# A change to a kernel

A Trainium2 kernel in raw Bass. Each change is traced through the code before it is run; then its result is given, and at the end why.

## The kernel

This version passes the check below. Parts that the changes do not touch are left out, as marked.

~~~python
import numpy as np
import concourse.bass as bass
from concourse import mybir
from concourse.alu_op_type import AluOpType as ALU
ACT = mybir.ActivationFunctionType
F32 = mybir.dt.float32
U32 = mybir.dt.uint32
I32 = mybir.dt.int32
F32R = mybir.dt.float32r
AX = mybir.AxisListType
P = 128
LN_EPS = 1e-5
MASKED = -3.0e38
class SbufMap:
    def __init__(self, nc):
        self.nc = nc
        self.at = -(-nc.sbuf_base // 32) * 32
    def region(self, nbytes):
        start, self.at = self.at, self.at + -(-nbytes // 32) * 32
        assert self.at <= self.nc.sbuf_usable_end, self.at
        return start
    def tensor(self, name, shape, dtype=F32):
        return self.inside([self.region(4 * int(np.prod(shape[1:]))), None], name, shape, dtype)
    def inside(self, cursor, name, shape, dtype=F32):
        nbytes = -(-4 * int(np.prod(shape[1:])) // 32) * 32
        t = self.nc.alloc_sbuf_tensor_at(name, shape, dtype, offset=cursor[0])
        cursor[0] += nbytes
        assert cursor[1] is None or cursor[0] <= cursor[1], name
        return t
def build(nc, x, ctxT, wqT, wkvT, woT, gateT, guT, dnT, sguT, sdnT, out):
    NB, SQ, H = x.shape
    L = ctxT.shape[0]
    C = H // P
    HD = 32
    NH = H // HD
    R = P // HD
    E = guT.shape[0]
    F = dnT.shape[1]
    FS = sdnT.shape[0]
    T = NB * SQ
    TOPK = 2
# ... lines 42 to 110 stand in the diff
    rowsum = sb("rowsum", [SQ, R, C])
    rrow = sb("rrow", [SQ, R, C])
    bn1, mv1, var1, rstd1 = (sb(n, [SQ, NB, k]) for n, k in (("bn1", 6), ("mv1", 2), ("var1", 1), ("rstd1", 1)))
    bn2, mv2, var2, rstd2 = (sb(n, [SQ, NB, k]) for n, k in (("bn2", 6), ("mv2", 2), ("var2", 1), ("rstd2", 1)))
    minus_half = sb("minus_half", [SQ, 1])
    sb = lambda name, shape, dtype=F32: m.inside(keep, name, shape, dtype)
    tri = sb("tri", [SQ, SQ])
    ones = sb("ones", [SQ, P])
# ... lines 119 to 122 left out
    rt = lambda name: sb(name, [SQ, NB, E])
# ... lines 124 to 127 left out
    picked = sb("picked", [SQ, NB + 1, E])
    before = sb("before", [SQ, NB + 1, E])
    count = sb("count", [P, E])
# ... lines 131 to 139 left out
    eid_f = sb("eid_f", [1, NT])
    eid = m.inside(small, "eid", [1, NT], I32)
    bank = [nc.alloc_psum_tensor(f"bank{i}", [P, 512], F32) for i in range(8)]
    S = bank[0:4]
    A, B, CC, D = bank[4:8]
# ... lines 145 to 158 stand in the diff
    def chunked(b, n=H):
        return b[0:SQ, 0:n]
    def wait_alone(eng, sem, value):
        eng.wait_ge(sem, value)
        eng.nop(nofuse=True)
    with nc.Block() as block:
        @block.sync
        def _(sp):
            sp.dma_start(ctx[:, :, :], ctxT[:, :, 0:SQ]).then_inc(s["ctx"], 16)
            sp.dma_start(xres[:, 0, :], x[0]).then_inc(s["x0"], 16)
            sp.dma_start(w_kv[:, :], wkvT).then_inc(s["wkv"], 16)
            sp.dma_start(xres[:, 1:NB, :], x[1:NB].rearrange("b q d -> q b d")).then_inc(s["xrest"], 16)
# ... lines 171 to 180 stand in the diff
                k2 = F // P * P
                at = w_dn[:, e * DN:(e + 1) * DN].rearrange("p (k d) -> p k d", d=H)
# ... lines 183 to 202 stand in the diff
                sp.dma_start(ys_dram[bass.ds(i * P, P), :], y_sb[:, :]).then_inc(s["yst"], 16)
            load_x(0)
            for i in (1, 2):
                sp.wait_ge(s["Tx"], i)
                load_x(i)
            with sp.Fori(3, NT) as i:
                sp.wait_ge(s["Tx"], i)
                load_x(i)
                sp.wait_ge(s["ey"], i - 2)
                store_y(i - 3)
            for i in range(NT - 3, NT):
                sp.wait_ge(s["ey"], i + 1)
                store_y(i)
            for b in range(NB):
                sp.wait_ge(s["fin"], b + 1)
                sp.dma_start(out[b], xres[:, b, :]).then_inc(s["out"], 16)
            sp.wait_ge(s["out"], 16 * NB)
        @block.gpsimd
        def _(pool):
# ... lines 222 to 235 left out
            def rstd(n, stats, var, rs, mv, own_sem, done):
# ... lines 237 to 239 left out
                pool.tensor_tensor(rs[:, n, :], var[:, n, :], minus_half[:, :], ALU.pow).then_inc(s[done], 1)
            for n in range(NB):
                rstd(n, "st1", var1, rstd1, mv1, "rs1a", "rs1b")
            pool.wait_ge(s["wo"], 16)
            pool.tensor_copy(w_o2[0][:, :, :], w_o[:, :, :]).then_inc(s["wo_hi"], 1)
            pool.wait_ge(s["wo_hi"], 1)
            pool.tensor_tensor(w_o2[1][:, :, :], w_o[:, :, :], w_o2[0][:, :, :].bitcast(F32), ALU.subtract)\
                .then_inc(s["wo_lo"], 1)
# ... lines 248 to 256 left out
            own(pool.iota(thresh[:, :, :], [[0, E], [P, T // P]], base=0, channel_multiplier=0,
                          allow_small_or_imprecise_dtypes=True))
            own(pool.iota(tile_no[:, :, :], [[1, NT], [0, E]], base=0, channel_multiplier=0,
                          allow_small_or_imprecise_dtypes=True))
# ... lines 261 to 276 stand in the diff
                last = w_dn[0:w, bass.ds(e * DN + 2 * H, H)]
                if not first:
                    pool.wait_ge(s["edn"], len(FK) * i)
# ... lines 280 to 282 left out
                    .then_inc(s["dn_lo2"], 1)
                wait_alone(pool, s["dn_hi"], 2 * (i + 1))
                pool.tensor_tensor(dn2[1][:, 1, :], w_dn[:, bass.ds(e * DN + H, H)], dn2[0][:, 1, :].bitcast(F32),
# ... lines 286 to 293 stand in the diff
            pool.wait_ge(s["pad"], 2)
            dn_parts(0, first=True)
            with pool.Fori(1, NT) as i:
                dn_parts(i)
            pool.wait_ge(s["yst"], 16 * NT)
            for b in range(NB):
                for k in range(TOPK):
                    pool.indirect_dma_start(
                        out=y_tok[:, b, k, :], out_offset=None, in_=ys_dram[:, :],
                        in_offset=bass.IndirectOffsetOnAxis(ap=slot_i[:, k, b:b + 1], axis=0)).then_inc(s_gat[b], 16)
        @block.tensor
        def _(pe):
            def transposes(dst, src):
                for c in range(C):
                    ins = pe.transpose(dst[:, c * SQ:(c + 1) * SQ], src[:, c * P:(c + 1) * P], ident[0:SQ, 0:SQ])
                return ins
            def product(dst, terms, start=True, stop=True):
                passes = [(a[i], b[j]) for a, b in terms for i, j in ((1, 0), (0, 1), (0, 0))]
                for n, (a, b) in enumerate(passes):
                    ins = pe.matmul(dst, a, b, start=start and n == 0, stop=stop and n == len(passes) - 1)
                return ins
            def both(pair, *at):
                return tuple(t[at] for t in pair)
            every = slice(None)
            def t1(n, bank_):
                pe.wait_ge(s["xn"], n + 1)
                transposes(bank_, xn[n % 2]).then_inc(s["T1"], 1)
# ... lines 321 to 323 left out
            def k_proj(k, j, bank_):
                product(bank_[:, 0:W], [(both(w_kv2, every, slice(j * P, (j + 1) * P)),
                                         both(ctx2, every, slice(k * BLK, (k + 1) * BLK), every))]).then_inc(s["K"], 1)
# ... lines 327 to 329 left out
            def out_proj(n, first, last):
                pe.wait_ge(s["oT_hi"], n + 1)
                pe.wait_ge(s["oT_lo"], n + 1)
                ins = product(D[0:SQ, :], [(both(oT, every, c, every), both(w_o2, every, c, every))
                                           for c in range(first, last)], first == 0, last == C)
                if last == C:
# ... lines 336 to 342 stand in the diff
                pe.wait_ge(s["KT"], C * (k + 1))
                for c in range(C):
                    for r in range(R):
                        rows = slice(HD * r, HD * (r + 1))
                        ins = pe.matmul(S[r][0:SQ, c * SQ:(c + 1) * SQ], qT[k][rows, c, cols], kT[k][rows, c, cols],
                                        start=True, stop=True)
                        if c == C - 1:
                            ins.then_inc(s["S"], 1)
# ... lines 351 to 363 left out
            for n in range(BLK, NB):
                pe.wait_ge(s["QT"], n - BLK + 1)
                t1(n, bank[n])
            pe.wait_ge(s["xnT_hi"], BLK + 1)
            pe.wait_ge(s["xnT_lo"], BLK + 1)
# ... lines 369 to 371 left out
            def fill(j):
                q_proj(1, j, D)
                k_proj(1, j, CC)
            fill(0)
            for b in range(NB):
# ... lines 377 to 384 stand in the diff
                        pe.wait_ge(s["x1"], b - 1)
                    pe.wait_ge(s["KT"], C + b + 1)
                    if b >= 1:
# ... lines 388 to 399 stand in the diff
                        ins = pe.transpose((A, B)[r % 2][0:SQ, c * SQ:(c + 1) * SQ], prob[r][:, c, :],
                                           ident[0:SQ, 0:SQ])
                    ins.then_inc(s["PT"], 1)
                    if b >= 1 and r == 1:
                        pe.wait_ge(s["QT"], C * NBLK if b >= C - 1 else C + b + 2)
                        if b >= 2:
                            pe.wait_ge(s["x1"], b - 1)
                        if b == 1:
                            pe.wait_ge(s["wo_hi"], 1)
                            pe.wait_ge(s["wo_lo"], 1)
# ... lines 410 to 412 left out
                pe.wait_ge(s["KT"], C * NBLK if b >= C - 1 else C + b + 2)
                for h in range(NH):
                    r, c = h % R, h // R
                    if c == 0:
                        pe.wait_ge(s["probT"], R * b + r + 1)
                    ins = pe.matmul(CC[HD * r:HD * (r + 1), c * SQ:(c + 1) * SQ], v_sb[:, h * HD:(h + 1) * HD],
                                    probT[r][:, c, :], start=True, stop=True)
                ins.then_inc(s["O"], 1)
                if b + 1 < NB:
                    v_proj(b + 1)
# ... lines 423 to 470 stand in the diff
                for c in range(C):
                    pe.wait_ge(s["gu_hi"], C * i + c + 1)
                    pe.wait_ge(s["gu_lo"], C * i + c + 1)
                    for n, (x_, w_) in enumerate(((0, 1), (0, 0), (1, 0))):
                        for dst, f0 in ((S[0], 0), (S[1], F)):
                            ins = pe.matmul(dst[:, 0:F], xsT[x_][:, c, :], gu2[w_][:, c, f0:f0 + F],
                                            start=c == 0 and n == 0, stop=c == C - 1 and n == 2)
                    ins.then_inc(s["eg"], 1)
            def t_x(i):
                pe.wait_ge(s["xin"], 16 * i + 16)
                for c in range(C):
                    ins = pe.transpose(S[2][:, c * P:(c + 1) * P], xs_in[:, c * P:(c + 1) * P], ident[:, :])
                ins.then_inc(s["Tx"], 1)
            def down(i):
                pe.wait_ge(s["aT_hi"], i + 1)
                pe.wait_ge(s["aT_lo"], i + 1)
                for j in range(len(FK)):
# ... lines 488 to 492 left out
                    product(A[:, :], [(both(actT_e, every, j, every), both(dn2, every, j, every))],
                            j == 0, j == len(FK) - 1).then_inc(s["edn"], 1)
            def t_act(i):
                pe.wait_ge(s["eact"], i + 1)
# ... lines 497 to 506 stand in the diff
            gate_up(1)
            t_x(2)
            down(0)
            t_act(1)
            with pe.Fori(2, NT - 1) as i:
# ... lines 512 to 517 left out
            pe.wait_ge(s["ey"], NT - 2)
            down(NT - 2)
            t_act(NT - 1)
            pe.wait_ge(s["ey"], NT - 1)
            down(NT - 1)
        @block.scalar
        def _(act):
            def copy_out(dst, src, sem):
                act.activation(dst, src, ACT.Copy).then_inc(s[sem], 1)
            def as_chunks(b, w=SQ, p=P):
                return b[0:p, 0:C * w].rearrange("p (c q) -> p c q", c=C)
            def hi(dst, src, sem):
                copy_out(dst, src, sem)
            def put_xnT(n, bank_):
                act.wait_ge(s["T1"], n + 1)
                at = n % BLK * SQ
# ... lines 534 to 537 left out
            def put_kT(k, j, bank_):
                act.wait_ge(s["K"], C * k + j + 1)
                copy_out(kT[k][:, j, :], bank_[:, 0:W], "KT")
            def put_v(n):
                act.wait_ge(s["V"], n + 1)
# ... lines 543 to 549 stand in the diff
                    act.wait_ge(s["PT"], R * (b - 1) + r + 1)
                for c in range(C):
                    ins = act.activation(prob[r][:, c, :], score[r][:, c, :], ACT.Exp, bias=negmax[:, r, c:c + 1],
                                         accum_out=rowsum[:, r, c:c + 1])
                ins.then_inc(s["exp"], 1)
            def put_pT(b, r):
                act.wait_ge(s["PT"], R * b + r + 1)
                copy_out(probT[r][:, :, :], as_chunks((A, B)[r % 2], p=SQ), "probT")
            act.wait_ge(s["ctx"], 16)
            hi(ctx2[0][:, :, :], ctx[:, :, :], "ctx_hi")
            act.wait_ge(s["wkv"], 16)
# ... lines 561 to 563 left out
            act.wait_ge(s["wq"], 16)
# ... lines 565 to 574 left out
            put_kT(1, 0, CC)
            for b in range(NB):
                if 1 <= b + 1 < C:
                    put_qT(1, b + 1, D)
# ... lines 579 to 584 stand in the diff
                    if b + 1 < NB:
                        exps(b + 1, r // 2)
                act.wait_ge(s["O"], b + 1)
                hi(oT[0][:, :, :], as_chunks(CC), "oT_hi")
                if b + 1 < NB:
# ... lines 590 to 607 stand in the diff
            def expert(i):
                return act.value_load(eid[0:1, bass.ds(i, 1)], min_val=0, max_val=E - 1)
            def gu_hi(e, i, c, first=False):
# ... lines 611 to 613 left out
            def dn_hi(e, i, first=False):
                for j in range(2):
                    if not first:
                        act.wait_ge(s["edn"], len(FK) * (i - 1) + j + 1)
                    hi(dn2[0][:, j, :], w_dn[:, bass.ds(e * DN + j * H, H)], "dn_hi")
            def silu(i):
                act.wait_ge(s["eg"], C * (i + 1))
                act.activation(silu_e[:, :], S[0][:, 0:F], ACT.Silu).then_inc(s["esil"], 1)
            def put_y(i, wait=True):
                act.wait_ge(s["edn"], len(FK) * (i + 1))
# ... lines 624 to 629 left out
            def step(i, first=False, second=False):
# ... lines 631 to 635 left out
                gu_hi(e_next, i + 1, C - 1)
                dn_hi(e, i, first=first)
# ... lines 638 to 649 stand in the diff
                step(i)
            silu(NT - 1)
            dn_hi(expert(NT - 1), NT - 1)
            put_y(NT - 2)
# ... lines 654 to 656 left out
        def _(dve):
            def stats(n, bn, mv, own_sem, done):
                dve.bn_stats(bn[:, n, :], xres[:, n, :]).then_inc(s[own_sem], 1)
                dve.wait_ge(s[own_sem], n + 1)
# ... lines 661 to 667 stand in the diff
                hi_, lo_ = (t[at] for t in parts)
                dve.tensor_tensor(lo_, src, hi_.bitcast(F32), ALU.subtract).then_inc(s[sem], 1)
            def as_chunks(b, w=SQ):
                return b[:, 0:C * w].rearrange("p (c q) -> p c q", c=C)
            def stats1(n):
                stats(n, bn1, mv1, "bs1", "st1")
# ... lines 674 to 680 stand in the diff
            def add_attention(n):
                dve.wait_ge(s["op"], n + 1)
                dve.tensor_tensor(xres[:, n, :], xres[:, n, :], D[0:SQ, :], ALU.add).then_inc(s["x1"], 1)
# ... lines 684 to 693 stand in the diff
                                         in0=S[r][0:SQ, 0:C * SQ], scalar=SCALE,
                                         in1=mask[:, :, :].rearrange("p c k -> p (c k)"),
                                         op0=ALU.mult, op1=ALU.add).then_inc(s["ms"], 1)
                dve.wait_ge(s["ms"], R * b + r + 1)
                dve.tensor_reduce(negmax[:, r, :], score[r][:, :, :], AX.X, ALU.max, negate=True)\
                   .then_inc(s["mask"], 1)
            def normalised(b, r):
                dve.wait_ge(s["exp"], R * b + r + 1)
                dve.reciprocal(rrow[:, r, :], rowsum[:, r, :]).then_inc(s["rr"], 1)
                dve.wait_ge(s["rr"], R * b + r + 1)
# ... lines 704 to 706 left out
            whole = slice(None)
            dve.wait_ge(s["x0"], 16)
            stats1(0)
            dve.wait_ge(s["ctx"], 16)
            lo(ctx2, ctx[:, :, :], "ctx_hi", 1, "ctx_lo", (whole, whole, whole))
            apply1(0)
            dve.wait_ge(s["wkv"], 16)
# ... lines 714 to 742 left out
            for r in range(R):
                normalised(0, r)
            for b in range(NB):
# ... lines 746 to 751 stand in the diff
                    normalised(b + 1, 0)
                    normalised(b + 1, 1)
                if b >= 1:
                    apply2(b - 1)
                lo(oT, as_chunks(CC), "oT_hi", b + 1, "oT_lo", (whole, whole, whole))
                if b + 1 < NB:
# ... lines 758 to 773 stand in the diff
                ins.then_inc(s["rtc"], 1)
                dve.wait_ge(s["rtc"], cnt[0])
            def over_e(v):
                return v.unsqueeze(2).to_broadcast([SQ, NB, E])
            def pick(p, top, first, oh):
                link(dve.tensor_reduce(top, p[:, :, :], AX.X, ALU.max))
                link(dve.tensor_tensor(eq[:, :, :], p[:, :, :], over_e(top), ALU.is_equal))
# ... lines 781 to 790 stand in the diff
            link(dve.tensor_reduce(lsum[:, :], pexp[:, :, :], AX.X, ALU.add))
            link(dve.reciprocal(lrec[:, :], lsum[:, :]))
            link(dve.tensor_tensor(prb[:, :, :], pexp[:, :, :], over_e(lrec[:, :]), ALU.mult))
# ... lines 794 to 797 left out
            link(dve.tensor_tensor(picked[:, 0:NB, :], oh1[:, :, :], oh2[:, :, :], ALU.add))
            for b in range(NB):
                last = dve.tensor_tensor(before[:, b + 1, :], before[:, b, :], picked[:, b, :], ALU.add)
# ... lines 801 to 809 stand in the diff
            link(dve.tensor_tensor(tilesb[:, :, :], tiles[:, :].unsqueeze(1).to_broadcast([P, E, E]),
# ... lines 811 to 817 stand in the diff
            with nc.allow_low_precision(reason="slots are whole numbers under 2^24, exact in both types"):
                dve.tensor_reduce(slot_i[:, 0, :], slot1[:, :, :], AX.X, ALU.add).then_inc(s["pos"], 1)
                dve.tensor_reduce(slot_i[:, 1, :], slot2[:, :, :], AX.X, ALU.add).then_inc(s["pos"], 1)
            link(dve.tensor_tensor(started[:, :, :], tile_no[:, :, :], base[0:1, :].unsqueeze(1).to_broadcast([1, NT, E]),
# ... lines 822 to 829 stand in the diff
                return dve.value_load(eid[0:1, bass.ds(i, 1)], min_val=0, max_val=E - 1)
            def gu_lo(e, i, c):
                lo(gu2, w_gu[:, bass.ds(e * GU + c * 2 * F, 2 * F)], "gu_hi", C * i + c + 1, "gu_lo", (whole, c, whole))
            def dn_lo(e, i):
                lo(dn2, w_dn[:, bass.ds(e * DN, H)], "dn_hi", 2 * i + 1, "dn_lo", (whole, 0, whole))
            def expert_act(i):
                dve.wait_ge(s["esil"], i + 1)
                dve.tensor_tensor(act_e[:, 0:F], S[1][:, 0:F], silu_e[:, :], ALU.mult).then_inc(s["eact"], 1)
# ... lines 838 to 892 left out
~~~

## The check

Each version is built for the chip and then run in the instruction-level simulator with its race detector on. The run must end, and the outputs must be finite and agree with the reference within bounds. A version can fail by a data race, a semaphore race, a deadlock, NaN or inf, wrong values, a read of memory that it has not written, or a refusal by the build. The simulator fills memory that was never written with NaN and refuses most reads of bytes that still belong to an earlier tile.

## Change 1, to the kernel above

~~~diff
--- before.py
+++ after.py
@@ -42,69 +42,80 @@
     NT = (TOPK * T + E * (P - 1)) // P
     FK = [(k, min(P, F - k)) for k in range(0, F, P)]
     FSK = [(k, min(P, FS - k)) for k in range(0, FS, P)]
-    NQ = 4
-    TQ = T // NQ
-    BQ = NB // NQ
+    NJ = len(FSK)
     SCALE = float(np.float32(1.0) / np.sqrt(np.float32(HD)))
-    assert L == P and NT == 21 and NB == 8 and R == 4 and TQ == BQ * SQ
+    assert L == P and NT == 21 and NB == 8 and R == 4
     m = SbufMap(nc)
     GU, DN = C * 2 * F, len(FK) * H
     w_exp_at = m.region(4 * E * (GU + DN))
     w_gu = nc.alloc_sbuf_tensor_at("w_gu", [P, E * GU], F32, offset=w_exp_at)
     w_dn = nc.alloc_sbuf_tensor_at("w_dn", [P, E * DN], F32, offset=w_exp_at + 4 * E * GU)
-    w_shared_at = m.region(4 * (C * 2 * FS + len(FSK) * H))
-    shared = [w_shared_at, m.at]
-    w_sgu = m.inside(shared, "w_sgu", [P, C, 2 * FS])
-    att2 = list(shared)
-    w_sdn = m.inside(shared, "w_sdn", [P, len(FSK), H])
+    shared_at = m.region(4 * 2 * (C * 2 * F + len(FK) * H))
+    shared_end = m.at
     xres = m.tensor("xres", [SQ, NB, H])
-    x2nT_at = m.region(4 * C * T)
-    x2nT = nc.alloc_sbuf_tensor_at("x2nT", [P, C, T], F32, offset=x2nT_at)
+    x2T_at = m.region(4 * C * T)
     ident = m.tensor("ident", [P, P])
-    w_gate = m.tensor("w_gate", [P, C, E])
     small = [m.at, nc.sbuf_usable_end]
+    def loaded_and_split(cursor, name, shape):
+        at = cursor[0]
+        raw = m.inside(cursor, name, shape)
+        lo = nc.alloc_sbuf_tensor_at(name + "_lo", shape, F32R, offset=at)
+        return raw, (m.inside(cursor, name + "_hi", shape, F32R), lo)
+    w_gate, w_gate2 = loaded_and_split(small, "w_gate", [P, C, E])
     BLK = 4
     NBLK = NB // BLK
     W = BLK * SQ
-    att = [w_exp_at, w_shared_at]
-    def loaded_and_split(name, shape):
-        at = att[0]
-        raw = m.inside(att, name, shape)
-        lo = nc.alloc_sbuf_tensor_at(name + "_lo", shape, F32R, offset=at)
-        return raw, (m.inside(att, name + "_hi", shape, F32R), lo)
-    w_q, w_q2 = loaded_and_split("w_q", [P, C, H])
-    w_kv, w_kv2 = loaded_and_split("w_kv", [P, 2 * H])
-    w_o, w_o2 = loaded_and_split("w_o", [P, C, H])
-    ctx, ctx2 = loaded_and_split("ctx", [P, NB, SQ])
+    sh = [shared_at, shared_end]
+    w_sg, w_sg2 = zip(*(loaded_and_split(sh, f"w_sg{i}", [P, C, 2 * P]) for i in range(2)))
+    sg_end = sh[0]
+    act_at = shared_end - 2 * 4 * 2 * H - 3 * 4 * W
+    act_s, act_s2, silu_s = [None] * NBLK, [None] * NBLK, [None] * NBLK
+    act0_at = small[0]
+    for t, cursor in enumerate((small, [act_at, shared_end])):
+        act_s[t], act_s2[t] = loaded_and_split(cursor, f"act_s{t}", [P, W])
+        silu_s[t] = m.inside(cursor, f"silu_s{t}", [P, W])
+    sh = [shared_end - 2 * 4 * 2 * H, shared_end]
+    w_sd, w_sd2 = zip(*(loaded_and_split(sh, f"w_sd{i}", [P, H]) for i in range(2)))
+    lgT = m.inside(small, "lgT", [E, T])
+    att = [w_exp_at, shared_at]
+    wq_at = att[1] - 2 * 4 * C * H
+    w_q, w_q2 = loaded_and_split([wq_at, att[1]], "w_q", [P, C, H])
+    w_kv, w_kv2 = loaded_and_split(att, "w_kv", [P, 2 * H])
+    w_o, w_o2 = loaded_and_split(att, "w_o", [P, C, H])
+    ctx, ctx2 = loaded_and_split(att, "ctx", [P, NB, SQ])
     mask = m.inside(att, "mask", [SQ, C, SQ])
     xn = [m.inside(att, f"xn{i}", [SQ, H]) for i in range(2)]
     xnT = (m.inside(att, "xnT_hi", [P, C, W], F32R), m.inside(att, "xnT_lo", [P, C, W], F32R))
     qT = [m.inside(att, f"qT{i}", [P, C, W]) for i in range(NBLK)]
     kT = [m.inside(att, f"kT{i}", [P, C, W]) for i in range(NBLK)]
     v_sb = m.inside(att, "v_sb", [SQ, H])
-    score = [m.inside(att2, f"score{r}", [SQ, C, SQ]) for r in range(R)]
+    score_at = [sg_end, shared_end - 2 * 4 * 2 * H]
+    score = [m.inside(score_at, f"score{r}", [SQ, C, SQ]) for r in range(R)]
     prob = [m.inside(att, f"prob{r}", [SQ, C, SQ]) for r in range(R)]
     probT = [m.inside(att, f"probT{r}", [SQ, C, SQ]) for r in range(R)]
-    oT = (m.inside(att2, "oT_hi", [P, C, SQ], F32R), m.inside(att2, "oT_lo", [P, C, SQ], F32R))
-    keep = [att[0], w_shared_at]
+    oT = tuple(nc.alloc_sbuf_tensor_at(f"oT_{part}", [P, C, SQ], F32R, offset=at)
+               for part, at in (("hi", act0_at), ("lo", act0_at + 4 * W)))
+    x2T = (nc.alloc_sbuf_tensor_at("x2T_hi", [P, C, T], F32R, offset=x2T_at),
+           nc.alloc_sbuf_tensor_at("x2T_lo", [P, C, T], F32R, offset=wq_at))
+    keep = [att[0], wq_at]
     keep_from = keep[0]
-    x2n = m.inside(keep, "x2n", [SQ, H])
-    x2n_all = m.inside(keep, "x2n_all", [SQ, NB, H])
-    loop = [x2nT_at, x2nT_at + 4 * C * T]
+    x2n = m.inside(keep, "x2n", [SQ, NB, H])
+    dn_end = [w_exp_at + 4 * (E * GU + (e + 1) * DN) for e in range(E)]
+    n_early = sum(end <= keep_from for end in dn_end)
+    n_late = sum(end > wq_at for end in dn_end)
+    loop = [x2T_at, x2T_at + 4 * C * T]
     pair = lambda cursor, name, shape: tuple(m.inside(cursor, f"{name}_{part}", shape, F32R) for part in ("hi", "lo"))
     xsT = pair(loop, "xsT", [P, C, P])
     silu_e = m.inside(loop, "silu_e", [P, F])
     act_e = m.inside(loop, "act_e", [P, len(FK) * P])
     actT_e = pair(loop, "actT_e", [P, len(FK), P])
     y_sb = m.inside(loop, "y_sb", [P, H])
-    parts = [w_shared_at, w_shared_at + 4 * (C * 2 * FS + len(FSK) * H)]
+    parts = [shared_at, shared_end]
     gu2 = pair(parts, "gu", [P, C, 2 * F])
     dn2 = pair(parts, "dn", [P, len(FK), H])
-    gath = [w_shared_at, m.at]
+    gath = [shared_at, shared_end]
     y_tok = m.inside(gath, "y_tok", [SQ, NB, TOPK, H])
     sb = lambda name, shape, dtype=F32: m.inside(small, name, shape, dtype)
-    silu_s = [sb(f"silu_s{i}", [P, TQ]) for i in range(2)]
-    actT_s = sb("actT_s", [P, len(FSK), TQ])
     xs_in = sb("xs_in", [P, H])
     zeros = xs_in
     negmax = sb("negmax", [SQ, R, C])
@@ -145,14 +156,14 @@
     xs_dram = nc.dram_tensor("xs_dram", [NT * P, H], F32, kind="Internal")
     ys_dram = nc.dram_tensor("ys_dram", [NT * P, H], F32, kind="Internal")
     names = (
-        "x0 xrest wq wkv wo wgate ctx sgu sdnw we "
+        "x0 xrest wq wkv wo wgate ctx wsg wsd we we_late "
         "const zt sel zero "
-        "ctx_hi ctx_lo wkv_hi wkv_lo wq_hi wq_lo wo_hi wo_lo "
+        "ctx_hi ctx_lo wkv_hi wkv_lo wq_hi wq_lo wo_hi wo_lo wg_hi wg_lo wsg_hi wsg_lo wsd_hi wsd_lo "
         "bs1 st1 rs1a rs1b xn T1 xnT_hi xnT_lo Q QT K KT V Vs "
         "S ms mask exp rr prob PT probT O oT_hi oT_lo "
-        "op x1 bs2 st2 rs2a rs2b x2n cp T2 x2T "
-        "lg rt rtc lexp trip rank pos scat "
-        "sg ssil sact sdn sres "
+        "op x1 bs2 st2 rs2a rs2b x2n T2 x2T_hi x2T_lo "
+        "lgT lgs lg rt rtc lexp trip rank pos scat "
+        "sg ssil sact sact_hi sact_lo sdn sres "
         "pad pad_act xin Tx xs_hi xs_lo gu_hi gu_lo dn_hi dn_hi2 dn_lo dn_lo2 eg esil eact Ta aT_hi aT_lo edn ey yst fin out").split()
     s = {n: nc.alloc_semaphore(f"s_{n}") for n in names}
     s_gat = [nc.alloc_semaphore(f"s_gat{b}") for b in range(NB)]
@@ -171,10 +182,20 @@
             sp.dma_start(w_q[:, :, :], wqT.rearrange("(c p) d -> p c d", p=P)).then_inc(s["wq"], 16)
             sp.dma_start(w_o[:, :, :], woT.rearrange("(c p) d -> p c d", p=P)).then_inc(s["wo"], 16)
             sp.dma_start(w_gate[:, :, :], gateT).then_inc(s["wgate"], 16)
+            def load_sg(j):
+                k, w = FSK[j]
+                for n in range(2):
+                    sp.dma_start(w_sg[j % 2][:, :, n * w:(n + 1) * w], sguT[:, :, n * FS + k:n * FS + k + w])\
+                        .then_inc(s["wsg"], 16)
+            def load_sd(j):
+                k, w = FSK[j]
+                sp.dma_start(w_sd[j % 2][0:w, :], sdnT[k:k + w, :]).then_inc(s["wsd"], 16)
+            for j in range(2):
+                load_sg(j)
+                load_sd(j)
             sp.wait_ge(s["zt"], 1)
             sp.dma_start(xs_dram[:, :].rearrange("(n p) d -> p n d", p=P),
                          zeros[:, :].unsqueeze(1).to_broadcast([P, NT, H])).then_inc(s["zero"], 16)
-            sp.dma_start(w_sgu[:, :, :], sguT).then_inc(s["sgu"], 16)
             def load_gu(e, sem):
                 sp.dma_start(w_gu[:, e * GU:(e + 1) * GU], guT[e].rearrange("p c f -> p (c f)")).then_inc(sem, 16)
             def load_dn(e, sem):
@@ -183,20 +204,36 @@
                 sp.dma_start(at[:, 0:k2 // P, :],
                              dnT[e, 0:k2, :].rearrange("(k p) d -> p k d", p=P)).then_inc(sem, 16)
                 sp.dma_start(at[0:F - k2, k2 // P, :], dnT[e, k2:F, :]).then_inc(sem, 16)
-            n_early = sum(w_exp_at + 4 * (E * GU + (e + 1) * DN) <= keep_from for e in range(E))
             sp.wait_ge(s["op"], NB)
-            whole = FS // P * P
-            sp.dma_start(w_sdn[:, 0:whole // P, :],
-                         sdnT[0:whole, :].rearrange("(k p) d -> p k d", p=P)).then_inc(s["sdnw"], 16)
-            sp.dma_start(w_sdn[0:FS - whole, whole // P, :], sdnT[whole:FS, :]).then_inc(s["sdnw"], 16)
-            for e in range(E):
+            def next_sg(j):
+                sp.wait_ge(s["sg"], NBLK * (j - 1))
+                load_sg(j)
+            def next_sd(j):
+                sp.wait_ge(s["sdn"], NB * (j - 1))
+                load_sd(j)
+            for e in range(0, 2):
+                load_gu(e, s["we"])
+            next_sg(2)
+            for e in range(2, 5):
+                load_gu(e, s["we"])
+            next_sg(3)
+            next_sd(2)
+            for e in range(5, E):
                 load_gu(e, s["we"])
             for e in range(n_early):
                 load_dn(e, s["we"])
+            next_sg(4)
+            next_sd(3)
+            next_sg(5)
+            next_sd(4)
             sp.wait_ge(s["pos"], 3)
             sp.wait_ge(s["scat"], 16 * TOPK * NB)
-            for e in range(n_early, E):
+            for e in range(n_early, E - n_late):
                 load_dn(e, s["we"])
+            next_sd(5)
+            sp.wait_ge(s["sg"], NBLK * NJ)
+            for e in range(E - n_late, E):
+                load_dn(e, s["we_late"])
             def load_x(i):
                 sp.dma_start(xs_in[:, :], xs_dram[bass.ds(i * P, P), :]).then_inc(s["xin"], 16)
             def store_y(i):
@@ -261,16 +298,14 @@
             pool.memset(before[:, 0:1, :], 0.0).then_inc(s["const"], 1)
             for n in range(NB):
                 rstd(n, "st2", var2, rstd2, mv2, "rs2a", "rs2b")
-                pool.wait_ge(s["x2n"], n + 1)
-                pool.tensor_copy(x2n_all[:, n, :], x2n[:, :]).then_inc(s["cp"], 1)
             pool.wait_ge(s["zero"], 16)
-            pool.wait_ge(s["cp"], NB)
+            pool.wait_ge(s["x2n"], NB)
             pool.wait_ge(s["pos"], 2)
             for b in range(NB):
                 for k in range(TOPK):
                     pool.indirect_dma_start(
                         out=xs_dram[:, :], out_offset=bass.IndirectOffsetOnAxis(ap=slot_i[:, k, b:b + 1], axis=0),
-                        in_=x2n_all[:, b, :], in_offset=None).then_inc(s["scat"], 16)
+                        in_=x2n[:, b, :], in_offset=None).then_inc(s["scat"], 16)
             def dn_parts(i, first=False):
                 e = pool.value_load(eid[0:1, bass.ds(i, 1)], min_val=0, max_val=E - 1)
                 w = FK[-1][1]
@@ -286,8 +321,9 @@
                                    ALU.subtract).then_inc(s["dn_lo2"], 1)
             assert len(FK) == 3
             pool.wait_ge(s["pos"], 3)
-            pool.wait_ge(s["we"], 16 * 3 * E)
-            pool.wait_ge(s["sdn"], NB)
+            pool.wait_ge(s["we"], 16 * (3 * E - 2 * n_late))
+            pool.wait_ge(s["we_late"], 16 * 2 * n_late)
+            pool.wait_ge(s["sdn"], NB * NJ)
             rest = FK[-1][1]
             for t in (dn2[0], dn2[1]):
                 pool.memset(t[rest:P, len(FK) - 1, :].bitcast(F32), 0.0).then_inc(s["pad"], 1)
@@ -336,7 +372,9 @@
                     ins.then_inc(s["op"], 1)
             def t2(n):
                 pe.wait_ge(s["x2n"], n + 1)
-                transposes(B, x2n).then_inc(s["T2"], 1)
+                for c in range(C):
+                    ins = pe.transpose(B[:, c * SQ:(c + 1) * SQ], x2n[:, n, c * P:(c + 1) * P], ident[0:SQ, 0:SQ])
+                ins.then_inc(s["T2"], 1)
             def scores(b):
                 k, cols = b // BLK, slice(b % BLK * SQ, (b % BLK + 1) * SQ)
                 pe.wait_ge(s["QT"], C * (k + 1))
@@ -377,8 +415,6 @@
                 if b + 1 < NB:
                     pe.wait_ge(s["mask"], R * (b + 1))
                     scores(b + 1)
-                if b >= 2:
-                    t2(b - 2)
                 if 1 <= b + 1 < C:
                     pe.wait_ge(s["QT"], C + b + 1)
                     if b >= 2:
@@ -388,12 +424,15 @@
                         pe.wait_ge(s["oT_hi"], b)
                         pe.wait_ge(s["oT_lo"], b)
                     fill(b + 1)
+                if b >= 2:
+                    t2(b - 2)
                 for r in range(R):
                     pe.wait_ge(s["prob"], R * b + r + 1)
                     if r == 0:
                         pe.wait_ge(s["Vs"], b + 1)
                     if r == 1 and b >= 2:
-                        pe.wait_ge(s["x2T"], b - 1)
+                        pe.wait_ge(s["x2T_hi"], b - 1)
+                        pe.wait_ge(s["x2T_lo"], b - 1)
                     if r >= 2:
                         pe.wait_ge(s["probT"], R * b + r - 1)
                     for c in range(C):
@@ -423,48 +462,79 @@
             t2(NB - 2)
             pe.wait_ge(s["x1"], NB - 1)
             out_proj(NB - 1, 0, C)
-            def shared_block(q):
-                for j, (k, w) in enumerate(FSK):
-                    n = len(FSK) * q + j
-                    G, U = S[j % 2], S[2 + j % 2]
-                    if j >= 2:
-                        wait_alone(pe, s["sact"], n - 1)
-                    for dst, f0 in ((G, k), (U, FS + k)):
-                        for c in range(C):
-                            ins = pe.matmul(dst[0:w, 0:TQ], w_sgu[:, c, f0:f0 + w], x2nT[:, c, bass.ds(q * TQ, TQ)],
-                                            start=c == 0, stop=c == C - 1)
-                    ins.then_inc(s["sg"], 1)
-                pe.wait_ge(s["sdnw"], 32)
-                for t in range(BQ):
-                    dst = (A, D)[t]
-                    for j, (k, w) in enumerate(FSK):
-                        if t == 0:
-                            pe.wait_ge(s["sact"], len(FSK) * q + j + 1)
-                        ins = pe.matmul(dst[0:SQ, :], actT_s[0:w, j, t * SQ:(t + 1) * SQ], w_sdn[0:w, j, :],
-                                        start=j == 0, stop=j == len(FSK) - 1)
-                    ins.then_inc(s["sdn"], 1)
-            pe.wait_ge(s["sgu"], 16)
+            def shared_gu(j, t):
+                k, w = FSK[j]
+                n = NBLK * j + t
+                dst = (S[2 * t], S[2 * t + 1])
+                if t == 0:
+                    pe.wait_ge(s["wsg_hi"], j + 1)
+                    pe.wait_ge(s["wsg_lo"], j + 1)
+                if j >= 1:
+                    pe.wait_ge(s["sact"], n - NBLK + 1)
+                cols = slice(t * W, (t + 1) * W)
+                for f0 in range(0, 2 * w, P):
+                    ins = product(dst[f0 // P][:, 0:W], [(both(w_sg2[j % 2], every, c, slice(f0, f0 + P)),
+                                                          both(x2T, every, c, cols)) for c in range(C)])
+                ins.then_inc(s["sg"], 1)
+            out_bank = (B, CC, D, A)
+            def shared_down(j, t):
+                k, w = FSK[j]
+                pe.wait_ge(s["wsd_hi"], j + 1)
+                pe.wait_ge(s["wsd_lo"], j + 1)
+                pe.wait_ge(s["sact_hi"], NBLK * j + t + 1)
+                pe.wait_ge(s["sact_lo"], NBLK * j + t + 1)
+                for i in range(BLK):
+                    n = NB * j + t * BLK + i
+                    if n >= BLK:
+                        pe.wait_ge(s["sres"], n - BLK + 1)
+                    if n == BLK - 1:
+                        pe.wait_ge(s["rt"], 1)
+                    if n == NB + BLK - 1:
+                        pe.wait_ge(s["pos"], 2)
+                    product(out_bank[i][0:SQ, :], [(both(act_s2[t], slice(0, w), slice(i * SQ, (i + 1) * SQ)),
+                                                    both(w_sd2[j % 2], slice(0, w), every))]).then_inc(s["sdn"], 1)
+            def logits(t):
+                product((CC, D)[t][0:E, 0:W], [(both(w_gate2, every, c, every), both(x2T, every, c, slice(t * W, (t + 1) * W)))
+                                               for c in range(C)]).then_inc(s["lgT"], 1)
             pe.wait_ge(s["mask"], R * NB)
-            pe.wait_ge(s["x2T"], NB - 1)
+            shared_gu(0, 0)
+            pe.wait_ge(s["x2T_hi"], NB - 1)
+            pe.wait_ge(s["x2T_lo"], NB - 1)
+            t2(NB - 1)
+            pe.wait_ge(s["oT_lo"], NB)
+            pe.wait_ge(s["wg_hi"], 1)
+            pe.wait_ge(s["wg_lo"], 1)
+            logits(0)
+            pe.wait_ge(s["x2T_hi"], NB)
+            pe.wait_ge(s["x2T_lo"], NB)
+            shared_gu(0, 1)
             pe.wait_ge(s["x1"], NB)
-            t2(NB - 1)
-            shared_block(0)
-            pe.wait_ge(s["x2T"], NB)
-            pe.wait_ge(s["wgate"], 16)
+            logits(1)
+            shared_gu(1, 0)
+            pe.wait_ge(s["lgs"], NBLK)
             for b in range(NB):
-                for c in range(C):
-                    ins = pe.matmul(B[0:SQ, b * E:(b + 1) * E], x2nT[:, c, b * SQ:(b + 1) * SQ], w_gate[:, c, :],
-                                    start=c == 0, stop=c == C - 1)
+                ins = pe.transpose(A[0:SQ, b * E:(b + 1) * E], lgT[:, b * SQ:(b + 1) * SQ], ident[0:E, 0:E])
             ins.then_inc(s["lg"], 1)
-            pe.wait_ge(s["sres"], BQ)
-            shared_block(1)
+            shared_down(0, 0)
+            shared_gu(1, 1)
+            shared_down(0, 1)
+            shared_gu(2, 0)
             pe.wait_ge(s["trip"], 1)
-            pe.matmul(B[0:SQ, 0:NB * E], tri[:, :], picked[:, 0:NB, :], start=True, stop=False)
-            pe.matmul(B[0:SQ, 0:NB * E], ones[:, 0:SQ], before[:, 0:NB, :], start=False, stop=True).then_inc(s["rank"], 1)
-            pe.matmul(CC[:, 0:E], ones[:, :], before[:, NB, :], start=True, stop=True).then_inc(s["rank"], 1)
-            with pe.Fori(2, NQ) as q:
-                pe.wait_ge(s["sres"], BQ * q)
-                shared_block(q)
+            pe.wait_ge(s["sres"], NB)
+            pe.matmul(A[0:SQ, 0:NB * E], tri[:, :], picked[:, 0:NB, :], start=True, stop=False)
+            pe.matmul(A[0:SQ, 0:NB * E], ones[:, 0:SQ], before[:, 0:NB, :], start=False, stop=True).then_inc(s["rank"], 1)
+            pe.matmul(A[:, NB * E:(NB + 1) * E], ones[:, :], before[:, NB, :], start=True, stop=True)\
+                .then_inc(s["rank"], 1)
+            shared_down(1, 0)
+            shared_gu(2, 1)
+            shared_down(1, 1)
+            for j in range(3, NJ):
+                shared_gu(j, 0)
+                shared_down(j - 1, 0)
+                shared_gu(j, 1)
+                shared_down(j - 1, 1)
+            shared_down(NJ - 1, 0)
+            shared_down(NJ - 1, 1)
             def gate_up(i):
                 pe.wait_ge(s["xs_hi"], i + 1)
                 pe.wait_ge(s["xs_lo"], i + 1)
@@ -497,10 +567,10 @@
                 for j in range(len(FK)):
                     ins = pe.transpose(S[3][:, j * P:(j + 1) * P], act_e[:, j * P:(j + 1) * P], ident[:, :])
                 ins.then_inc(s["Ta"], 1)
-            pe.wait_ge(s["sres"], NB)
             t_x(0)
             gate_up(0)
             t_x(1)
+            pe.wait_ge(s["sres"], NB * NJ)
             pe.wait_ge(s["pad"], 2)
             pe.wait_ge(s["pad_act"], 1)
             t_act(0)
@@ -543,7 +613,15 @@
                 copy_out(v_sb[:, :], A[0:SQ, :], "Vs")
             def put_x2T(n):
                 act.wait_ge(s["T2"], n + 1)
-                copy_out(x2nT[:, :, n * SQ:(n + 1) * SQ], as_chunks(B), "x2T")
+                hi(x2T[0][:, :, n * SQ:(n + 1) * SQ], as_chunks(B), "x2T_hi")
+            def sg_hi(j):
+                act.wait_ge(s["wsg"], 32 * (j + 1))
+                w2 = 2 * FSK[j][1]
+                hi(w_sg2[j % 2][0][:, :, 0:w2], w_sg[j % 2][:, :, 0:w2], "wsg_hi")
+            def sd_hi(j):
+                act.wait_ge(s["wsd"], 16 * (j + 1))
+                w = FSK[j][1]
+                hi(w_sd2[j % 2][0][0:w, :], w_sd[j % 2][0:w, :], "wsd_hi")
             def exps(b, r):
                 act.wait_ge(s["mask"], R * b + r + 1)
                 if b >= 1:
@@ -579,6 +657,12 @@
                     put_kT(1, b + 1, CC)
                 if b >= 2:
                     put_x2T(b - 2)
+                if b < 2:
+                    sg_hi(b)
+                    sd_hi(b)
+                if b == 2:
+                    act.wait_ge(s["wgate"], 16)
+                    hi(w_gate2[0][:, :, :], w_gate[:, :, :], "wg_hi")
                 for r in range(0, R, 2):
                     put_pT(b, r)
                     put_pT(b, r + 1)
@@ -590,18 +674,38 @@
                     put_v(b + 1)
                     exps(b + 1, 2)
                     exps(b + 1, 3)
-            def shared_silu(q):
-                for j, (k, w) in enumerate(FSK):
-                    act.wait_ge(s["sg"], len(FSK) * q + j + 1)
-                    act.activation(silu_s[j % 2][0:w, :], S[j % 2][0:w, 0:TQ], ACT.Silu).then_inc(s["ssil"], 1)
+            def shared_act(j, t):
+                w = FSK[j][1]
+                n = NBLK * j + t
+                act.wait_ge(s["sg"], n + 1)
+                act.activation(silu_s[t][0:w, :], S[2 * t][0:w, 0:W], ACT.Silu).then_inc(s["ssil"], 1)
+                if j >= 1:
+                    act.wait_ge(s["sdn"], NB * (j - 1) + BLK * (t + 1))
+                act.wait_ge(s["sact"], n + 1)
+                hi(act_s2[t][0][0:w, :], act_s[t][0:w, :], "sact_hi")
+            def put_logits(t):
+                act.wait_ge(s["lgT"], t + 1)
+                copy_out(lgT[:, t * W:(t + 1) * W], (CC, D)[t][0:E, 0:W], "lgs")
             put_x2T(NB - 2)
+            shared_act(0, 0)
             put_x2T(NB - 1)
-            shared_silu(0)
+            put_logits(0)
+            shared_act(0, 1)
+            put_logits(1)
+            sg_hi(2)
+            shared_act(1, 0)
             act.wait_ge(s["rt"], 1)
             act.activation(pexp[:, :, :], logit[:, :, :], ACT.Exp).then_inc(s["lexp"], 1)
-            shared_silu(1)
-            with act.Fori(2, NQ) as q:
-                shared_silu(q)
+            shared_act(1, 1)
+            sg_hi(3)
+            sd_hi(2)
+            for j in range(2, NJ):
+                shared_act(j, 0)
+                shared_act(j, 1)
+                if j + 2 < NJ:
+                    sg_hi(j + 2)
+                if j + 1 < NJ:
+                    sd_hi(j + 1)
             def xs_hi(i):
                 act.wait_ge(s["Tx"], i + 1)
                 hi(xsT[0][:, :, :], as_chunks(S[2], w=P), "xs_hi")
@@ -638,12 +742,13 @@
                 if not first:
                     put_y(i - 1, wait=not second)
                 aT_hi(i)
-            act.wait_ge(s["sdn"], NB)
             act.wait_ge(s["pos"], 3)
-            act.wait_ge(s["we"], 16 * 3 * E)
+            act.wait_ge(s["we"], 16 * (3 * E - 2 * n_late))
+            act.wait_ge(s["sdn"], NB * NJ)
             xs_hi(0)
             for c in range(C):
                 gu_hi(expert(0), 0, c, first=True)
+            act.wait_ge(s["we_late"], 16 * 2 * n_late)
             step(0, first=True)
             step(1, second=True)
             with act.Fori(2, NT - 1) as i:
@@ -661,7 +766,7 @@
                 dve.bn_aggr(mv[:, n, :], bn[:, n, :]).then_inc(s[done], 1)
             def apply(n, dst, mv, rs, ready, done):
                 dve.wait_ge(s[ready], n + 1)
-                dve.tensor_scalar(dst[:, :], xres[:, n, :], mv[:, n, 0:1], rs[:, n, :],
+                dve.tensor_scalar(dst, xres[:, n, :], mv[:, n, 0:1], rs[:, n, :],
                                   ALU.subtract, ALU.mult).then_inc(s[done], 1)
             def lo(parts, src, hi_sem, value, sem, at):
                 dve.wait_ge(s[hi_sem], value)
@@ -674,7 +779,7 @@
             def apply1(n):
                 if n >= 2:
                     dve.wait_ge(s["T1"], n - 1)
-                apply(n, xn[n % 2], mv1, rstd1, "rs1b", "xn")
+                apply(n, xn[n % 2][:, :], mv1, rstd1, "rs1b", "xn")
             def xnT_lo(n, bank_):
                 at = n % BLK * SQ
                 lo(xnT, as_chunks(bank_), "xnT_hi", n + 1, "xnT_lo", (slice(None), slice(None), slice(at, at + SQ)))
@@ -684,10 +789,15 @@
                 dve.wait_ge(s["x1"], n + 1)
                 stats(n, bn2, mv2, "bs2", "st2")
             def apply2(n):
-                if n >= 1:
-                    dve.wait_ge(s["cp"], n)
-                    dve.wait_ge(s["T2"], n)
-                apply(n, x2n, mv2, rstd2, "rs2b", "x2n")
+                apply(n, x2n[:, n, :], mv2, rstd2, "rs2b", "x2n")
+            def x2T_lo(n):
+                lo(x2T, as_chunks(B), "x2T_hi", n + 1, "x2T_lo", (slice(None), slice(None), slice(n * SQ, (n + 1) * SQ)))
+            def sg_lo(j):
+                at = (slice(None), slice(None), slice(0, 2 * FSK[j][1]))
+                lo(w_sg2[j % 2], w_sg[j % 2][at], "wsg_hi", j + 1, "wsg_lo", at)
+            def sd_lo(j):
+                at = (slice(0, FSK[j][1]), slice(None))
+                lo(w_sd2[j % 2], w_sd[j % 2][at], "wsd_hi", j + 1, "wsd_lo", at)
             def masked(b, r):
                 dve.wait_ge(s["S"], R * b + r + 1)
                 dve.scalar_tensor_tensor(out=score[r][:, :, :].rearrange("p c k -> p (c k)"),
@@ -746,6 +856,13 @@
                 if b + 1 < NB:
                     for r in range(R):
                         masked(b + 1, r)
+                if b >= 2:
+                    x2T_lo(b - 2)
+                if b < 2:
+                    sg_lo(b)
+                    sd_lo(b)
+                if b == 2:
+                    lo(w_gate2, w_gate[:, :, :], "wg_hi", 1, "wg_lo", (whole, whole, whole))
                 if b >= 1:
                     add_attention(b - 1)
                 if b + 1 < NB:
@@ -758,16 +875,23 @@
                     normalised(b + 1, 2)
                     normalised(b + 1, 3)
             add_attention(NB - 1)
+            x2T_lo(NB - 2)
             apply2(NB - 1)
-            def shared_act(q):
-                for j, (k, w) in enumerate(FSK):
-                    dve.wait_ge(s["ssil"], len(FSK) * q + j + 1)
-                    dve.tensor_tensor(actT_s[0:w, j, :], S[2 + j % 2][0:w, 0:TQ], silu_s[j % 2][0:w, :], ALU.mult)\
-                       .then_inc(s["sact"], 1)
-                for t in range(BQ):
-                    dve.wait_ge(s["sdn"], BQ * q + t + 1)
-                    at = xres[:, bass.ds(q * BQ + t, 1), :].rearrange("q b d -> q (b d)")
-                    dve.tensor_tensor(at, at, (A, D)[t][0:SQ, :], ALU.add).then_inc(s["sres"], 1)
+            def shared_act(j, t):
+                k, w = FSK[j]
+                n = NBLK * j + t
+                dve.wait_ge(s["ssil"], n + 1)
+                if j >= 1:
+                    dve.wait_ge(s["sdn"], NB * (j - 1) + BLK * (t + 1))
+                up = S[2 * t + 1][0:w, 0:W] if 2 * w > P else S[2 * t][w:2 * w, 0:W]
+                dve.tensor_tensor(act_s[t][0:w, :], up, silu_s[t][0:w, :], ALU.mult).then_inc(s["sact"], 1)
+                lo(act_s2[t], act_s[t][0:w, :], "sact_hi", n + 1, "sact_lo", (slice(0, w), whole))
+            def add_shared(j, t):
+                for i in range(BLK):
+                    b = t * BLK + i
+                    dve.wait_ge(s["sdn"], NB * j + b + 1)
+                    dve.tensor_tensor(xres[:, b, :], xres[:, b, :], (B, CC, D, A)[i][0:SQ, :], ALU.add)\
+                       .then_inc(s["sres"], 1)
             cnt = [0]
             def link(ins):
                 cnt[0] += 1
@@ -781,10 +905,14 @@
                 link(dve.tensor_tensor(cand[:, :, :], eq[:, :, :], down8[:, :, :], ALU.mult))
                 link(dve.tensor_reduce(first[:, :], cand[:, :, :], AX.X, ALU.max))
                 link(dve.tensor_tensor(oh[:, :, :], down8[:, :, :], over_e(first[:, :]), ALU.is_equal))
-            shared_act(0)
+            shared_act(0, 0)
+            x2T_lo(NB - 1)
+            shared_act(0, 1)
+            sg_lo(2)
+            shared_act(1, 0)
             dve.wait_ge(s["lg"], 1)
             dve.wait_ge(s["const"], 4)
-            lg = B[0:SQ, 0:NB * E].rearrange("p (b e) -> p b e", e=E)
+            lg = A[0:SQ, 0:NB * E].rearrange("p (b e) -> p b e", e=E)
             link(dve.tensor_reduce(lmax[:, :], lg, AX.X, ALU.max))
             dve.tensor_tensor(logit[:, :, :], lg, over_e(lmax[:, :]), ALU.subtract).then_inc(s["rt"], 1)
             dve.wait_ge(s["lexp"], 1)
@@ -801,9 +929,14 @@
                 if b < NB - 1:
                     link(last)
             last.then_inc(s["trip"], 1)
-            shared_act(1)
+            add_shared(0, 0)
+            shared_act(1, 1)
+            add_shared(0, 1)
+            sg_lo(3)
+            sd_lo(2)
+            shared_act(2, 0)
             dve.wait_ge(s["rank"], 2)
-            link(dve.tensor_copy(count[:, :], CC[:, 0:E]))
+            link(dve.tensor_copy(count[:, :], A[:, NB * E:(NB + 1) * E]))
             link(dve.tensor_tensor(overs[:, :, :], count[:, :].unsqueeze(2).to_broadcast([P, E, T // P]),
                                    thresh[:, :, :], ALU.is_gt))
             link(dve.tensor_reduce(tiles[:, :], overs[:, :, :], AX.X, ALU.add))
@@ -811,7 +944,7 @@
                                    below[:, :, :], ALU.mult))
             link(dve.tensor_reduce(base[:, :], tilesb[:, :, :], AX.X, ALU.add))
             link(dve.scalar_tensor_tensor(out=slot[:, :, :], in0=base[0:SQ, :].unsqueeze(1).to_broadcast([SQ, NB, E]),
-                                          scalar=float(P), in1=B[0:SQ, 0:NB * E].rearrange("p (b e) -> p b e", e=E),
+                                          scalar=float(P), in1=A[0:SQ, 0:NB * E].rearrange("p (b e) -> p b e", e=E),
                                           op0=ALU.mult, op1=ALU.add))
             link(dve.tensor_tensor(slot1[:, :, :], slot[:, :, :], oh1[:, :, :], ALU.mult))
             link(dve.tensor_tensor(slot2[:, :, :], slot[:, :, :], oh2[:, :, :], ALU.mult))
@@ -822,8 +955,22 @@
                                    ALU.is_ge))
             link(dve.tensor_reduce(eid_f[:, :], started[:, :, :], AX.X, ALU.add))
             dve.tensor_scalar(eid[:, :], eid_f[:, :], -1.0, None, ALU.add).then_inc(s["pos"], 1)
-            with dve.Fori(2, NQ) as q:
-                shared_act(q)
+            add_shared(1, 0)
+            shared_act(2, 1)
+            add_shared(1, 1)
+            sg_lo(4)
+            sd_lo(3)
+            for j in range(3, NJ):
+                shared_act(j, 0)
+                add_shared(j - 1, 0)
+                shared_act(j, 1)
+                add_shared(j - 1, 1)
+                if j + 2 < NJ:
+                    sg_lo(j + 2)
+                if j + 1 < NJ:
+                    sd_lo(j + 1)
+            add_shared(NJ - 1, 0)
+            add_shared(NJ - 1, 1)
             def xs_lo(i):
                 lo(xsT, as_chunks(S[2], P), "xs_hi", i + 1, "xs_lo", (whole, whole, whole))
             def expert(i):
~~~

### Trace

1. The diff, hunk by hunk:
   - Layout: `w_sgu`, `w_sdn`, `actT_s` and `x2n_all` go. `score` and `oT` move.
   - Semaphores: `wsg`, `wsd`, `we_late`, the split counts, `lgT`, `lgs`, `sact_hi/lo`, `x2T_hi/lo`. `cp` goes.
   - SP: the shared weights are streamed chunk by chunk.
   - Pool: the `x2n` copy goes, and the waits before `dn_parts` change.
   - PE: `t2` moves after `fill`. `shared_gu`, `shared_down` and `logits` replace `shared_block`. Routing moves from B and CC to A.
   - ACT: `sg_hi`, `sd_hi`, `shared_act`, `put_logits`, new tail waits.
   - DVE: `x2T_lo`, `sg_lo`, `sd_lo`, a new `shared_act`, `add_shared`, and routing placed among them.

2. Shapes: `NB == 8`, `R == 4`, `BLK = 4`, `NBLK = 2`. `out_proj` fills `D[0:SQ, :]`, 512 columns, from C chunks of H, so H = 512 and C = 4. The SP calls go up to `next_sg(5)` and `next_sd(5)`, so NJ = 6. SQ, E and F are not printed, so a byte total cannot be formed.

3. Do `oT` and `act_s[0]` collide? `oT_hi` sits at `act0_at` and `oT_lo` one `4*W` further, under `act_s0` and `act_s0_hi`. The first write of `act_s[0]` is DVE `shared_act(0, 0)`, which waits `ssil` 1, which follows `sg` 1 from PE. PE issues `out_proj(NB - 1, 0, C)` before `shared_gu(0, 0)`, and the Trainium skill's TensorE page says matmuls start and complete in program order. So the reads of `oT` are finished. ACT writes the hi part only after `act.wait_ge(s["sact"], n + 1)`. Those waits close it.

4. Do `score` and `act_s[1]` collide? The last chunk of `score` is read by ACT in `exps(7, 3)`. `act_s[1]` is first written after `ssil` 2, which ACT issues after the attention loop. The chain exp, prob, PT, O has passed by then, so the region is free.

5. Is bank B reused safely by `t2`? At b = 2, `t2(0)` writes B. The odd-r transposes then wait `x2T_hi` and `x2T_lo` >= b - 1 = 1 before r == 1 writes B. For n = 7, PE waits both at 7 before `t2(NB - 1)`. B holds nothing unread at that point.

6. Logits banks: `logits(0)` writes CC after `oT_lo` >= 8, and that DVE step itself waited `oT_hi`. `logits(1)` writes D after `x1` >= 8, when `add_attention(7)` has read D. `shared_down` at j = 0 then writes B, CC and D after `lgs` >= 2, when ACT has copied both logits out. These orders hold.

7. The weight stream: the first four `wsg` DMAs are issued without any wait between them: `load_sg(0)` gives +32 and `load_sg(1)` gives another +32. ACT's `sg_hi(0)` waits `32 * (j + 1)` = 32. Can chunk 1's increments meet that wait? The Trainium skill's DMA page says that two DMAs in flight sharing a semaphore can satisfy a lower threshold before the first has landed, since completion is not FIFO per issuing engine. No printed line separates them, and `wsd` >= 16 has the same shape. This is a possible semaphore race; whether it is met depends on how completions arrive and how the detector treats one queue.

8. The first trips of the shared phase, by engine in printed order:
   - PE: `shared_gu(0,0)`, `t2(7)`, `logits(0)`, `shared_gu(0,1)`, `logits(1)`, `shared_gu(1,0)`, the `lg` transposes, `shared_down(0,0)`, then the rest.
   - ACT: `put_x2T(6)`, `shared_act(0,0)`, `put_x2T(7)`, `put_logits(0)`, `shared_act(0,1)`, `put_logits(1)`, `sg_hi(2)`, `shared_act(1,0)`, `wait rt 1`.
   - DVE: `shared_act(0,0)`, `x2T_lo(7)`, `shared_act(0,1)`, `sg_lo(2)`, `shared_act(1,0)`, `wait lg 1`, the maximum, then the subtraction with `.then_inc(s["rt"], 1)`.

   `shared_gu(1,0)` has n = 2 and waits `sact` >= 1, met by DVE's first multiply. `sg_hi(2)` needs `wsg` 96; SP's `next_sg(2)` waits `sg` >= 2, met by `shared_gu(0,1)`. No block so far.

9. Does DVE's `shared_act(1, 0)` complete? With j = 1, t = 0 it waits `ssil` >= 3, which ACT gives because the silu comes before its own `sdn` wait. Then `dve.wait_ge(s["sdn"], NB * (j - 1) + BLK * (t + 1))` gives 8*0 + 4*1 = 4. So four products of `shared_down(0, 0)` must have finished.

10. How far does PE get in `shared_down(0, 0)`? `wsd_hi` 1, `wsd_lo` 1, `sact_hi` 1 and `sact_lo` 1 are all met. i = 0 gives n = 0, a product into B, `sdn` 1. i = 1 uses CC, `sdn` 2. i = 2 uses D, `sdn` 3. i = 3 gives n = 3 = `BLK - 1`, so `pe.wait_ge(s["rt"], 1)` comes before the product into A. `sdn` is 3 while PE stands there.

11. Can `rt` reach 1 from elsewhere? The printed increment is the one on the `logit` subtraction on DVE, placed after `shared_act(1, 0)` and after `dve.wait_ge(s["lg"], 1)`. DVE waits for `sdn` 4 in front of it, and the queue is in order. The only `sdn` increment is in `shared_down`, on PE, after the `rt` wait. PE therefore waits for DVE and DVE for PE. ACT is held in `shared_act(1, 0)` too: its `sdn` wait is also 4.

12. Is the `rt` wait real? It protects A, where `lg` lies until DVE has subtracted the maximum, and the fourth output bank is `A`. Both waits are unconditional for these indices: `j >= 1` holds and `n == BLK - 1` holds. No timing frees either side.

13. Remaining places, briefly. The `we` total: 16*E for gu plus 32*(E - n_late) for dn is 16*(3E - 2*n_late), matching the waits, and `we_late` has its own semaphore. For the last chunk, `up` reads `S[2 * t][w:2 * w]`; the operands are one PSUM and one SBUF tensor, which VectorE accepts. The run does not reach these.

14. Weighing: the cycle of steps 9 to 11 occurs on every schedule, since `sdn` stops at 3 with 4 wanted and `rt` stays at 0 with 1 wanted. The `wsg`/`wsd` sharing of step 7 comes earlier in the program, but depends on completion order and on the detector. The certain fault ranks first: the forecast is a deadlock among PE, DVE and ACT at the start of the shared phase, with a semaphore race as the alternative.

Verdict before the run: it deadlocks (chance of passing: 3 in 100).

### Result

The version failed with a semaphore race.

~~~text
SemaphoreRace: Activation (I-2403) waits for semaphore $107 s_wsg >= 32, which can be met by SP (I-185) (incremented it to 16), SP (I-186) (incremented it to 32) and also by SP (I-188) (incremented it to 48), SP (I-189) (incremented it to 64): on hardware the wait may pass after either.
~~~

## Trying a fix

Step 7 found it: `load_sg(1)`'s SP increments to 48 and 64 are unordered with Activation's wait for 32, which `load_sg(0)` should meet. `wsd` shares the slip. Each buffer gets its own semaphore. Steps 9 to 12's cycle also remains, so the patch reorders DVE.

~~~diff
--- before.py
+++ after.py
@@ -157,5 +157,5 @@
     ys_dram = nc.dram_tensor("ys_dram", [NT * P, H], F32, kind="Internal")
     names = (
-        "x0 xrest wq wkv wo wgate ctx wsg wsd we we_late "
+        "x0 xrest wq wkv wo wgate ctx wsg0 wsg1 wsd0 wsd1 we we_late "
         "const zt sel zero "
         "ctx_hi ctx_lo wkv_hi wkv_lo wq_hi wq_lo wo_hi wo_lo wg_hi wg_lo wsg_hi wsg_lo wsd_hi wsd_lo "
@@ -187,8 +187,8 @@
                 for n in range(2):
                     sp.dma_start(w_sg[j % 2][:, :, n * w:(n + 1) * w], sguT[:, :, n * FS + k:n * FS + k + w])\
-                        .then_inc(s["wsg"], 16)
+                        .then_inc(s[f"wsg{j % 2}"], 16)
             def load_sd(j):
                 k, w = FSK[j]
-                sp.dma_start(w_sd[j % 2][0:w, :], sdnT[k:k + w, :]).then_inc(s["wsd"], 16)
+                sp.dma_start(w_sd[j % 2][0:w, :], sdnT[k:k + w, :]).then_inc(s[f"wsd{j % 2}"], 16)
             for j in range(2):
                 load_sg(j)
@@ -616,9 +616,9 @@
                 hi(x2T[0][:, :, n * SQ:(n + 1) * SQ], as_chunks(B), "x2T_hi")
             def sg_hi(j):
-                act.wait_ge(s["wsg"], 32 * (j + 1))
+                act.wait_ge(s[f"wsg{j % 2}"], 32 * (j // 2 + 1))
                 w2 = 2 * FSK[j][1]
                 hi(w_sg2[j % 2][0][:, :, 0:w2], w_sg[j % 2][:, :, 0:w2], "wsg_hi")
             def sd_hi(j):
-                act.wait_ge(s["wsd"], 16 * (j + 1))
+                act.wait_ge(s[f"wsd{j % 2}"], 16 * (j // 2 + 1))
                 w = FSK[j][1]
                 hi(w_sd2[j % 2][0][0:w, :], w_sd[j % 2][0:w, :], "wsd_hi")
@@ -910,5 +910,4 @@
             shared_act(0, 1)
             sg_lo(2)
-            shared_act(1, 0)
             dve.wait_ge(s["lg"], 1)
             dve.wait_ge(s["const"], 4)
@@ -916,4 +915,5 @@
             link(dve.tensor_reduce(lmax[:, :], lg, AX.X, ALU.max))
             dve.tensor_tensor(logit[:, :, :], lg, over_e(lmax[:, :]), ALU.subtract).then_inc(s["rt"], 1)
+            shared_act(1, 0)
             dve.wait_ge(s["lexp"], 1)
             link(dve.tensor_reduce(lsum[:, :], pexp[:, :, :], AX.X, ALU.add))
@@ -935,5 +935,4 @@
             sg_lo(3)
             sd_lo(2)
-            shared_act(2, 0)
             dve.wait_ge(s["rank"], 2)
             link(dve.tensor_copy(count[:, :], A[:, NB * E:(NB + 1) * E]))
@@ -956,4 +955,5 @@
             link(dve.tensor_reduce(eid_f[:, :], started[:, :, :], AX.X, ALU.add))
             dve.tensor_scalar(eid[:, :], eid_f[:, :], -1.0, None, ALU.add).then_inc(s["pos"], 1)
+            shared_act(2, 0)
             add_shared(1, 0)
             shared_act(2, 1)
~~~

Each later load into a buffer follows the PE work that used the earlier one, hence ACT's wait. On DVE, `shared_act(1, 0)` now follows `rt`; `shared_act(2, 0)` follows `pos`, because its `sdn` 12 needs PE past `pos` 2, a second cycle. Two more semaphores should fit. Aliased regions and left-out lines, unreached by the failing run, are the remaining risk; a pass is likelier than not. Chance of passing: 72 in 100.

The patched version passed the check.

The pass shows that the race is gone and that the moved DVE lines run to the end; no hunk was tested alone, and the patched version was not run on a chip. It cures the fault. The multiplies that it moves on DVE could not have run at their old places, since each first waits for an `sdn` count that PE could not reach; but `shared_act(2, 0)` now follows even the third `pos` increment, although PE's wait asks for `pos` 2 only. Change 1's streaming stays.

## Why change 1 failed

A wait for a partial count of DMA increments is safe only if increments it does not count are ordered after it, or after those it counts. The Trainium skill's DMA page draws the consequence: one semaphore per in-flight slot. A chip could be harmed: that page reports stale data after such a wait on trn2. The passing kernel was protected by a single `sgu` DMA and a wait for the full 32 on `sdnw`.

The trace in hindsight. Step 7 found the real fault and its numbers hold, including `wsd`. It then closed with "whether it is met depends on how completions arrive and how the detector treats one queue", and step 14 ranked it second. The check lists "a semaphore race" as a failure in its own right, so no unlucky completion order is needed. The unwaited loads and the wait of 32 were enough to place it first: `sg_hi(0)` runs in the first attention trip, long before the shared phase.

The deadlock of steps 9 to 12 is sound by the code, but was not run, because the check stopped sooner. The trace missed a second cycle of the same shape: DVE's `shared_act(2, 0)` wants `sdn` 12, and PE's twelfth product waits for `pos` 2, which DVE gives later. The patched version moves both DVE calls behind the increments that PE awaits.

To carry over. When a change puts several DMAs on one semaphore, check for each partial wait whether an increment that it does not count is ordered neither after the wait nor after the increments that it counts; if so, the wait is a semaphore race by rule and ranks by its place in the program, ahead of a later certain deadlock.
